# A change to a kernel

A Trainium2 kernel in raw Bass. Each change is traced through the code before it is run; then its result is given, and at the end why.

## The inputs

From the reference program:

~~~python
kernel_name = 'mk_adj_resnorm_d4_adj_64_e7ca5b'
~~~

The reference program's inputs, by name, type and shape:

~~~text
x: float32 [8192, 64]
adj: float32 [8192, 8192]
L0_gnn_t: float32 [1]
L0_gnn_B: float32 [64, 64]
L0_gnn_W1: float32 [65, 256]
L0_gnn_b1: float32 [256]
L0_gnn_W2: float32 [256, 64]
L0_gnn_b2: float32 [64]
L1_gnn_weights: float32 [4, 64, 64]
L1_gnn_bias: float32 [64]
L2_gnn_W: float32 [128, 64]
L2_gnn_b: float32 [64]
L3_gnn_weight: float32 [64, 64]
L3_gnn_bias: float32 [64]
~~~

## The kernel

This version passes the check below. Parts that the changes do not touch are left out, as marked.

~~~python
import math
from collections import namedtuple
import concourse.bass as bass
from concourse import mybir
from concourse.alu_op_type import AluOpType as ALU
Pair = namedtuple("Pair", "c k r kind I J pr opens closes first_of_block")
def block_of(k, r, NB):
    return NB - 1 - r if k % 2 else r
def sweep_groups(k, NB):
    blocks = [block_of(k, r, NB) for r in range(NB)]
    out = []
    if k == 1:
        for r in range(NB):
            single, older = ("S", r, blocks[r:]), ("P", r, blocks[:r])
            out += [single] if r == 0 else [single, older] if r < 3 else [older, single]
        return out
    if k < 5:
        order = "D2 D1 D0 D3 D4 P1 D5 P2 D6 P3 D7 P4 P5 P6 P7"
    else:
        order = "D2 D1 D0 D3 D4 P1 D5 P2 P3 D6 P4 D7 P5 P6 P7"
    for name in order.split():
        r = int(name[1:])
        out.append((name[0], r, [blocks[r]] if name[0] == "D" else blocks[:r]))
    return out
def graph_layers(nc, at, x_rows, x_cols, t_col, b_t, w1, w1_t, b1_c, w2, bias_rows, l1_w, l2_w, l3_w,
                 ident, rank_mats, drop, out):
    f32, f32r, bf16 = mybir.dt.float32, mybir.dt.float32r, mybir.dt.bfloat16
    ACT = mybir.ActivationFunctionType
    AX = mybir.AxisListType.X
    P = 128
    D = x_cols.shape[0]
    N = x_cols.shape[1]
    BLK = 1024
    NB = N // BLK
    G = N // P
    Q = BLK // P
    NP = 4
    NR = 6
    NH = 3
    NW = 4
    HALF = 512
    HID = w1.shape[1]
    HC = HID // P
    EPS = 1e-5
    L2_EPS = 1e-12
    CUT = 100
    MARK = 256
    LN2 = math.log(2.0)
    SCALE = float(2 ** (127 - CUT))
    at_off = [nc.sbuf_base]
    def place(name, shape, dt, at_byte=None):
        size = 2 if dt == bf16 else 4
        for n in shape[1:]:
            size *= n
        off = (at_off[0] + 31) // 32 * 32 if at_byte is None else at_byte
        if at_byte is None:
            at_off[0] = off + size
        return nc.alloc_sbuf_tensor_at(name, shape, dt, offset=off), off
    T, T_at = place("T", [P, G, 2, 2, D], f32r)
    SV, SV_at = place("SV", [P, N], f32)
    O, _ = place("O", [P, G, D], f32)
# ... lines 62 to 65 left out
    TT, _ = place("TT", [D, BLK], f32, UT_at)
    OT, _ = place("OT", [P, BLK], f32, UT_at)
    ST1, GS_at = place("ST1", [P, Q, 2, D], f32r)
    ST = [place("ST0", [P, Q, 2, D], f32r, UT_at)[0], ST1]
    TX, _ = place("TX", [D + 1, BLK], f32, GS_at)
    hT, hT_at = place("hT", [P, HC, BLK], f32)
    xr, _ = place("xr", [P, Q, D], f32, hT_at)
    sq, _ = place("sq", [P, Q, D], f32, hT_at + 4 * Q * D)
    xo, _ = place("xo", [P, Q, D], f32, hT_at + 8 * Q * D)
    l1w_sb, _ = place("l1w_sb", [P, 4, D], f32, hT_at)
# ... lines 76 to 83 left out
    pick1, _ = place("pick1", [P, D + 1], f32)
# ... lines 85 to 88 left out
    l2w_sb, _ = place("l2w_sb", [D + 1, 2 * D], f32)
    l2wb, _ = place("l2wb", [P, D], f32)
    l3w_sb, _ = place("l3w_sb", [D, D], f32)
    both, _ = place("both", [P, D], f32)
    rank_b, _ = place("rank_b", [P, 2, P], bf16)
    bias, _ = place("bias", [P, 4, D], f32)
    RS, _ = place("RS", [P, G], f32)
    RD, _ = place("RD", [P, G], f32)
    st1, _ = place("st1", [P, Q], f32)
    st2, _ = place("st2", [P, Q], f32)
    st3, _ = place("st3", [P, Q], f32)
    w_bias, _ = place("w_bias", [P, 1], f32)
    spare, _ = place("spare", [P, 1], f32)
    S, _ = place("S", [P, G, 2 * D], f32r, SV_at)
    block_bytes = Q * 4 * D * 4
    M, _ = place("M", [P, Q, BLK], bf16, T_at + 6 * block_bytes)
    Wf, _ = place("Wf", [P, NW, BLK], f32r, T_at + 4 * block_bytes)
    assert at_off[0] <= nc.sbuf_usable_end, (at_off, nc.sbuf_usable_end)
    sem = nc.alloc_semaphore
    raw_in = [sem(f"raw_in{s}") for s in range(NR)]
    hi_done, lo_done = sem("hi_done"), sem("lo_done")
    hi_used, pair_done = sem("hi_used"), sem("pair_done")
    sv_act, sv_dve = sem("sv_act"), sem("sv_dve")
    ut_act, ut_dve = sem("ut_act"), sem("ut_dve")
    comb_done, psf_free = sem("comb_done"), sem("psf_free")
    h_done, tanh_done = sem("h_done"), sem("tanh_done")
    x_done, tp_done, tt_done, w_done = sem("x_done"), sem("tp_done"), sem("tt_done"), sem("w_done")
    xo_done, tpx_done, tx_done = sem("xo_done"), sem("tpx_done"), sem("tx_done")
    var_ready, sd_ready = sem("var_ready"), sem("sd_ready")
    v_done, t_init, res_done = sem("v_done"), sem("t_init"), sem("res_done")
    shi_done, s_done = sem("shi_done"), sem("s_done")
    st_done = sem("st_done")
    mix_done, mix_used = sem("mix_done"), sem("mix_used")
    dve_chain, pool_chain = sem("dve_chain"), sem("pool_chain")
    c_x, c_bias = [sem(f"c_x{b}") for b in range(NB)], sem("c_bias")
    c_hid, c_rest, c_w, c_xc = sem("c_hid"), sem("c_rest"), sem("c_w"), sem("c_xc")
    pool_ready, const_ready = sem("pool_ready"), sem("const_ready")
    half = [sem(f"half{h}") for h in range(2)]
    rank_done, wt_done, weigh_done = sem("rank_done"), sem("wt_done"), sem("weigh_done")
    ot_done, rows_done, rows_used = sem("ot_done"), sem("rows_done"), sem("rows_used")
    out_ready, out_all = sem("out_ready"), sem("out_all")
    ACC = [nc.alloc_psum_tensor(f"ACC{a}", [P, BLK], f32) for a in range(2)]
    PSF = nc.alloc_psum_tensor("PSF", [P, Q, P], f32)
    PST = nc.alloc_psum_tensor("PST", [P, BLK], f32)[:]
    PSF_flat = PSF[:].rearrange("p q n -> p (q n)")
    def ph(slot):
        return slice(D * slot, D * slot + D)
    def u_slot(k):
        return (k - 1) % 2
    def cols(I):
        return slice(I * BLK, (I + 1) * BLK)
    def gs(I):
        return slice(I * Q, (I + 1) * Q)
    pairs, acc_of, group_end, row_end, group_order = [], {}, {}, {}, []
    turn = 0
    for k in range(1, 6):
        for kind, r, blocks in sweep_groups(k, NB):
            acc_of[k, kind, r] = turn % 2
            turn += 1
            for J in blocks:
                for pr in range(NP):
                    pairs.append(Pair(len(pairs), k, r, kind, block_of(k, r, NB), J, pr,
                                      J == blocks[0] and pr == 0, J == blocks[-1] and pr == NP - 1, pr == 0))
            group_order.append((k, kind, r))
            group_end[k, kind, r] = row_end[k, r] = pairs[-1].c
    n_pairs = len(pairs)
    last_use = {(p.k, p.J): p.c for p in pairs}
    n_all = n_pairs + NB * NB * NP
# ... lines 157 to 164 left out
    def due(engine, c, step, k, r):
        at_c[engine].setdefault(c, []).append((step, k, r))
    due("DVE", 8, "consts", 1, 0)
    due("PE", 12, "mix", 1, 0)
    due("DVE", 16, "mixed", 1, 0)
    due("DVE", group_end[4, "D", 1], "one", 4, 0)
    for b in range(1, NB):
        due("DVE", (b - 1) * NP, "t_init", 0, b)
    for r in range(NB):
        c = row_end[1, r] - 16
        due("PE", c, "hid0", 1, r)
# ... lines 176 to 178 left out
    for k, kind, r in group_order:
# ... lines 180 to 217 left out
        elif r < NB - 1:
# ... lines 219 to 222 left out
                due("DVE", c + 2, "sum", k, r)
            due("PE", c + 2, "comb", k, r)
            due("DVE", c + 5, "fin_a", k, r)
            due("ACT", c + 7, "root", k, r)
            due("DVE", c + 7, "fin_b", k, r)
            due("ACT", c + 10, "root", k, r)
            due("DVE", c + 10, "fin_c", k, r)
            due("PE", c + 11, "tp", k, r)
            due("ACT", c + 14, "tt", k, r)
            due("PE", c + 16, "l3w", k, r)
            due("ACT", c + 20, "s_hi", k, r)
            due("DVE", c + 19, "s_lo", k, r)
        else:
            due("DVE", c - 3, "whole", k, r)
            due("PE", c - 2, "tpx", k, r)
            due("ACT", c, "tx", k, r)
            due("DVE", c + 1, "sum", k, r)
            due("PE", c + 3, "comb", k, r)
            due("DVE", c + 7, "fin_a", k, r)
            due("ACT", c + 5, "root", k, r)
            due("DVE", c + 10, "fin_b", k, r)
            due("ACT", c + 8, "root", k, r)
            due("DVE", c + 13, "fin_c", k, r)
            due("PE", c + 11, "tp", k, r)
            due("ACT", c + 12, "tt", k, r)
            due("PE", c + 13, "l3w", k, r)
            due("ACT", c + 14, "s_hi", k, r)
            due("DVE", c + 18, "s_lo", k, r)
    for I in range(NB - 1):
        c = n_pairs + (I + 1) * NP * NB - 1
        due("ACT", c + 2, "ot", 6, I)
        due("PE", c + 4, "rows", 6, I)
        due("DVE", c + 8, "out_a", 6, I)
        due("DVE", c + 9, "out_b", 6, I)
        due("DVE", c + 10, "out_c", 6, I)
        due("DVE", c + 11, "out_d", 6, I)
    def steps(engine, c):
        return at_c[engine].get(c, ())
    def numbered(engine, *names):
        count = {}
        for c in sorted(at_c[engine]):
            for step, k, r in at_c[engine][c]:
                if step in names:
                    count[step, k, r] = len(count) + 1
        return count
    act_sv = numbered("ACT", "diag", "keep")
    dve_sv = numbered("DVE", "diag", "sum")
    act_st = numbered("ACT", "st")
    d_turn = {(k, r): n for n, (k, kind, r) in enumerate(key for key in group_order if key[1] == "D")}
    d_end = {n: group_end[k, "D", r] for (k, r), n in d_turn.items()}
    act_ut = numbered("ACT", "ut")
    dve_ut = numbered("DVE", "ut")
    combs = numbered("PE", "comb")
    psf_put = numbered("PE", "comb", "w02", "l3w")
    psf_got = numbered("DVE", "fin_a", "res", "s_lo")
    assert [key[1:] for key in psf_put] == [key[1:] for key in psf_got]
    tps, whole_no = numbered("PE", "tp"), numbered("DVE", "whole")
    pst_turn = numbered("PE", "tp", "tpx")
    def sv_kept(k, I):
        return act_sv["keep", k, block_of(k, I, NB)]
    def readers(k, kind, r):
        if k == 1:
            kept = [(sv_act, act_sv["keep", k, r])] if kind == "P" else []
            if r and group_end[k, kind, r] == row_end[k, r]:
                return kept + [(ut_dve, dve_ut["ut", k, r])]
            return kept + [(ut_act, act_ut["ut", k, r])]
        if kind == "D":
            return [(sv_act, act_sv["diag", k, r])] + ([(sv_dve, dve_sv["diag", k, r])] if r < NB - 1 else [])
        return [(sv_dve, dve_sv["sum", k, r])] + ([(sv_act, act_sv["keep", k, r])] if k < 5 else [])
# ... lines 292 to 296 left out
    out_acc = (PST, PSF_flat)
    with nc.Block() as block:
        @block.sync
        def _(sp):
            for c in range(n_all):
                if c < NB * NP and c % NP == 0:
                    g = gs(pairs[c].J)
                    sp.dma_start(O[:, g], x_rows[:, g]).then_inc(c_x[c // NP], 16)
                    if c == 0:
                        sp.dma_start(bias[:], bias_rows).then_inc(c_bias, 16)
                if c < n_pairs:
                    I, J, pr = pairs[c].I, pairs[c].J, pairs[c].pr
                else:
                    I, o = divmod(c - n_pairs, NB * NP)
                    J, pr = divmod(NB * NP - 1 - o, NP)
                s, before = c % NR, c - NR
                if 0 <= before < n_pairs:
                    sp.wait_ge(pair_done, before + 1)
                elif before >= n_pairs:
                    sp.wait_ge(half[0], 2 * (before - n_pairs) + 2)
                    sp.wait_ge(half[1], 2 * (before - n_pairs) + 2)
                sp.dma_start(raw[:, s], at[(I * NB + J) * NP + pr].rearrange(
                    "p (s i) -> p s i", s=2)).then_inc(raw_in[s], 16)
        @block.gpsimd
        def _(pool):
            for n, src in enumerate((w1_t, b1_c, t_col)):
                pool.dma_start(hb_sb[:, n, :], src).then_inc(c_hid, 16)
            for lo_p in (0, D):
                pool.dma_start(l1w_sb[lo_p:lo_p + D], l1_w).then_inc(c_rest, 16)
                pool.dma_start(l2wb[lo_p:lo_p + D], l2_w[:, D:2 * D]).then_inc(c_rest, 16)
            pool.dma_start(rank_f[:], rank_mats).then_inc(c_rest, 16)
            pool.dma_start(eye[:], ident).then_inc(c_rest, 16)
            pool.dma_start(bt_sb[:], b_t).then_inc(c_rest, 16)
            pool.dma_start(drop_sb[:], drop).then_inc(c_rest, 16)
            for dst, src in ((w1_sb[:], w1), (w2_sb[:], w2), (l2w_sb[0:D], l2_w), (l3w_sb[:], l3_w),
                             (l2w_sb[D:D + 1, 0:D], bias_rows[0:1, 2, :])):
                pool.dma_start(dst, src).then_inc(c_w, 16)
            pool.dma_start(SV[0:D, :], x_cols).then_inc(c_xc, 16)
            nc.gpsimd.memset(pick1[:], 0.0).then_inc(pool_chain, 1)
            pool.wait_ge(pool_chain, 1)
            nc.gpsimd.memset(l2w_sb[D:D + 1, D:2 * D], 0.0).then_inc(pool_chain, 1)
            pool.wait_ge(pool_chain, 2)
            for b in range(NB):
                g = gs(block_of(1, b, NB))
                nc.gpsimd.memset(T[:, g, 0, 1].bitcast(f32), 1.0)
                nc.gpsimd.memset(T[:, g, 1, 1].bitcast(f32), 0.0).then_inc(pool_ready, 1)
        @block.scalar
        def _(act):
            roots = [0]
            def split_hi(c):
                act.wait_ge(raw_in[c % NR], 16 * (c // NR + 1))
                if c >= NH:
                    act.wait_ge(hi_used, c - NH + 1)
                    act.wait_ge(lo_done, c - NH + 1)
                nc.scalar.copy(hi[:, c % NH], raw[:, c % NR]).then_inc(hi_done, 1)
            def weights(m):
                act.wait_ge(rank_done, m + 1)
                if m >= NW:
                    act.wait_ge(weigh_done, m - NW + 1)
                nc.scalar.activation(Wf[:, m % NW, :], rank_banks[m % 2], ACT.Exp, scale=-LN2,
                                     bias=w_bias[:, 0:1]).then_inc(wt_done, 1)
            def root():
                roots[0] += 1
                act.wait_ge(var_ready, roots[0])
                nc.scalar.activation(st2[:], st1[:], ACT.Sqrt).then_inc(sd_ready, 1)
            def evacuate_out(I):
                act.wait_ge(weigh_done, (I + 1) * G)
                nc.scalar.copy(OT[:], out_acc[I % 2]).then_inc(ot_done, 1)
            def step(what, k, r):
                I, u, v = block_of(k, r, NB), ph(u_slot(k)), ph(1 - u_slot(k))
                if what == "diag":
                    part = v if r < NB - 1 else slice(0, P)
                    act.wait_ge(pair_done, group_end[k, "D", r] + 1)
                    nc.scalar.copy(SV[part, cols(I)], ACC[acc_of[k, "D", r]][part, :]).then_inc(sv_act, 1)
                elif what == "st":
                    act.wait_ge(v_done, v_count[k - 1, I])
                    if k == 3:
                        act.wait_ge(pair_done, d_end[d_turn[k, r] - 2] + 1)
                        src, dst = T[:, gs(I), :, u_slot(k)], ST[d_turn[k, r] % 2][:]
                    else:
                        act.wait_ge(pair_done, last_use[k - 1, I] + 1)
                        src, dst = T[:, gs(I), 1, u_slot(k)], T[:, gs(I), 0, 1 - u_slot(k)]
                    nc.scalar.copy(dst, src.bitcast(f32)).then_inc(st_done, 1)
                elif what == "ut":
                    kind = "S" if r < 3 else "P"
                    act.wait_ge(pair_done, group_end[k, kind, r] + 1)
                    if r:
                        act.wait_ge(w_done, r)
                    nc.scalar.copy(UT[:], ACC[acc_of[k, kind, r]][:]).then_inc(ut_act, 1)
                elif what == "keep":
                    if k == 1:
                        act.wait_ge(pair_done, group_end[k, "P", r] + 1)
                    else:
                        act.wait_ge(comb_done, combs["comb", k, r])
                    nc.scalar.copy(SV[v, cols(I)], ACC[acc_of[k, "P", r]][v, :]).then_inc(sv_act, 1)
                elif what in ("tanh0", "tanh1"):
                    c = int(what[-1])
                    if c == 0:
                        act.wait_ge(mix_done, 1)
                        if r:
                            act.wait_ge(res_done, r)
                    act.wait_ge(h_done, 2 * r + c + 1)
                    nc.scalar.activation(hT[:, c, :], PST, ACT.Tanh, bias=hb_sb[:, 0, c:c + 1]).then_inc(
                        tanh_done, 1)
                elif what == "root":
                    root()
                elif what == "tt":
                    act.wait_ge(tp_done, tps["tp", k, r])
                    src = PSF_flat if (k, r) == (5, NB - 1) else PST
                    nc.scalar.copy(TT[:], src[0:D, :]).then_inc(tt_done, 1)
                elif what == "tx":
                    act.wait_ge(tpx_done, r + 1)
                    nc.scalar.copy(TX[0:D, :], PST[0:D, :]).then_inc(tx_done, 1)
                elif what == "s_hi":
                    act.wait_ge(w_done, NB + r + 1)
                    nc.scalar.activation(S[:, gs(I), 0:D], PSF[:, :, 0:D], ACT.Copy, scale=SCALE).then_inc(
                        shi_done, 1)
                elif what == "ot":
                    evacuate_out(r)
            for c in range(n_all):
                if c < n_pairs:
                    split_hi(c)
                else:
# ... lines 420 to 422 left out
                    step(*args)
            evacuate_out(NB - 1)
            nc.scalar.activation(spare[:], w_bias[:], ACT.Sqrt, scale=0.0)
            act.wait_ge(var_ready, roots[0] + 1)
            nc.scalar.activation(RD[:], RS[:], ACT.Sqrt).then_inc(sd_ready, 1)
            for I in range(NB):
                act.wait_ge(out_ready, I + 1)
                act.dma_start(out[I], O[:, gs(I), :]).then_inc(out_all, 16)
            act.wait_ge(out_all, 16 * NB)
        @block.vector
        def _(dve):
            links, roots = [0], [0]
            tt, ts = nc.vector.tensor_tensor, nc.vector.tensor_scalar
            stt, copy = nc.vector.scalar_tensor_tensor, nc.vector.tensor_copy
            a0, a1 = ph(0), ph(1)
            def link(ins):
                links[0] += 1
                ins.then_inc(dve_chain, 1)
                dve.wait_ge(dve_chain, links[0])
            def over_feats(col):
                return col.unsqueeze(2).broadcast_to([P, Q, D])
            def over_rows(row):
                return row.unsqueeze(1).broadcast_to([P, Q, D])
            def first_operand(b):
                g = gs(block_of(1, b, NB))
                dve.wait_ge(c_x[b], 16)
                link(copy(T[:, g, 0, 0], O[:, g]))
                tt(T[:, g, 1, 0], O[:, g], T[:, g, 0, 0].bitcast(f32), ALU.subtract).then_inc(t_init, 1)
                dve.wait_ge(c_bias, 16)
                dve.wait_ge(t_init, b + 1)
                link(tt(O[:, g], O[:, g], over_rows(bias[:, 0, :]), ALU.add))
            def consts():
                dve.wait_ge(c_hid, 48)
                dve.wait_ge(c_rest, 16 * 8)
                dve.wait_ge(pool_ready, 1)
                link(tt(hb_sb[:, 0, :], hb_sb[:, 0, :], hb_sb[:, 2, :], ALU.mult))
                tt(hb_sb[:, 0, :], hb_sb[:, 0, :], hb_sb[:, 1, :], ALU.add)
                copy(rank_b[:], rank_f[:])
                copy(pick1[a0, 0:D], bt_sb[:])
# ... lines 462 to 470 left out
                nc.vector.memset(w_bias[:], -LN2 * (127 - CUT + MARK))
                ts(comb4[:], l1w_sb[:, 3, :], 2.0, None, ALU.mult).then_inc(const_ready, 1)
            def split_lo(c):
                p = pairs[c]
                dve.wait_ge(hi_done, c + 1)
                tt(lo[:, c % NR], raw[:, c % NR], hi[:, c % NH].bitcast(f32), ALU.subtract).then_inc(lo_done, 1)
            def count(m):
# ... lines 478 to 482 left out
                for h in range(2):
# ... lines 484 to 487 left out
                    else:
                        dve.wait_ge(half[h], m)
                        ins = stt(M[:, (m + 1) % Q, part], src, 0.0, M[:, m % Q, part], ALU.not_equal, ALU.add)
                    ins.then_inc(half[h], 1)
            def row_sums():
                link(nc.vector.tensor_reduce(st1[:], xr[:], AX, ALU.add))
            def centre():
                row_sums()
                link(stt(xr[:], over_feats(st1[:]), -1.0 / D, xr[:], ALU.mult, ALU.add))
                link(tt(sq[:], xr[:], xr[:], ALU.mult))
                link(nc.vector.tensor_reduce(st1[:], sq[:], AX, ALU.add))
                ts(st1[:], st1[:], 1.0 / D, EPS, ALU.mult, ALU.add).then_inc(var_ready, 1)
            def rooted():
                roots[0] += 1
                dve.wait_ge(sd_ready, roots[0])
            def scale():
                rooted()
                link(nc.vector.reciprocal(st3[:], st2[:]))
                return tt(xr[:], xr[:], over_feats(st3[:]), ALU.mult)
            def write_v(k, I, src):
                dst = T[:, gs(I), :, 1 - u_slot(k)]
                if k == 1:
                    dst, src = dst[:, :, :, 0:D - 1], src[:, :, 0:D - 1]
                link(copy(dst[:, :, 0], src))
                return tt(dst[:, :, 1], src, dst[:, :, 0].bitcast(f32), ALU.subtract)
            def fin_a(k, r, I):
                g, f0, f1 = gs(I), PSF[:, :, 0:D], PSF[:, :, D:2 * D]
                dve.wait_ge(comb_done, combs["comb", k, r])
                if k == 1:
                    link(copy(RS[:, g], PSF[:, :, D]))
                    link(tt(sq[:], PST[:, 0:Q * D].rearrange("p (q d) -> p q d", q=Q), over_feats(RS[:, g]),
                            ALU.mult))
                    tt(xr[:], f0, sq[:], ALU.subtract).then_inc(psf_free, 1)
                    dve.wait_ge(psf_free, psf_put["comb", k, r])
                    link(tt(xr[:], xr[:], O[:, g, :], ALU.add))
                    centre()
                elif k == 2:
                    write_v(k, I, f0).then_inc(v_done, 1)
                    tt(O[:, g, :], O[:, g, :], f1, ALU.add).then_inc(psf_free, 1)
                elif k == 3:
                    link(tt(xr[:], f0, xo[:], ALU.subtract))
                    write_v(k, I, xr[:]).then_inc(v_done, 1)
                    tt(O[:, g, :], O[:, g, :], f1, ALU.add).then_inc(psf_free, 1)
                elif k == 4:
                    tt(xr[:], f0, O[:, g, :], ALU.add).then_inc(psf_free, 1)
                    dve.wait_ge(psf_free, psf_put["comb", k, r])
                    centre()
                else:
                    link(tt(sq[:], f1, over_feats(RD[:, g]), ALU.mult))
                    if r:
                        dve.wait_ge(tp_done, tps["tp", k, r - 1])
                    tt(xr[:], f0, sq[:], ALU.add).then_inc(psf_free, 1)
                    dve.wait_ge(psf_free, psf_put["comb", k, r])
                    link(stt(sq[:], xr[:], 0.0, xr[:], ALU.max, ALU.mult))
                    nc.vector.tensor_reduce(st1[:], sq[:], AX, ALU.add).then_inc(var_ready, 1)
            def fin_b(k, I):
                if k == 5:
                    rooted()
                    link(ts(st3[:], st2[:], L2_EPS, None, ALU.max))
                    link(nc.vector.reciprocal(st3[:], st3[:]))
                    link(stt(xr[:], xr[:], 0.0, over_feats(st3[:]), ALU.max, ALU.mult))
                    link(tt(xr[:], xr[:], xo[:], ALU.add))
                    centre()
                else:
                    ins = scale()
                    if k == 1:
                        ins.then_inc(x_done, 1)
                        dve.wait_ge(x_done, block_of(1, I, NB) + 1)
                    else:
                        link(ins)
                    write_v(k, I, xr[:]).then_inc(v_done, 1)
            def step(what, k, r):
                I, u = block_of(k, r, NB), ph(u_slot(k))
                g = gs(I)
# ... lines 562 to 565 left out
                elif what == "mixed":
                    dve.wait_ge(mix_done, 1)
                    copy(comb2[:], PSF[:, 0, :]).then_inc(mix_used, 1)
                elif what == "one":
                    dve.wait_ge(pair_done, group_end[3, "D", NB - 1] + 1)
                    nc.vector.memset(TX[D:D + 1, :], 1.0)
                elif what == "ut":
                    kind = "P" if r < 3 else "S"
                    dve.wait_ge(ut_act, act_ut["ut", k, r])
                    if kind == "P":
                        dve.wait_ge(sv_act, act_sv["keep", k, r])
                    dve.wait_ge(pair_done, group_end[k, kind, r] + 1)
                    tt(UT[:], UT[:], ACC[acc_of[k, kind, r]][:], ALU.add).then_inc(ut_dve, 1)
                elif what == "diag":
                    dve.wait_ge(pair_done, group_end[k, "D", r] + 1)
                    dve.wait_ge(sv_act, sv_kept(k - 1, I))
                    tt(SV[u, cols(I)], SV[u, cols(I)], ACC[acc_of[k, "D", r]][u, :], ALU.add).then_inc(sv_dve, 1)
                elif what == "sum":
                    part = u if k < 5 else slice(0, P)
                    dve.wait_ge(pair_done, group_end[k, "P", r] + 1)
                    dve.wait_ge(sv_act, act_sv["diag", k, r])
                    if r < NB - 1:
                        dve.wait_ge(sv_dve, dve_sv["diag", k, r])
                    tt(SV[part, cols(I)], SV[part, cols(I)], ACC[acc_of[k, "P", r]][part, :], ALU.add).then_inc(
                        sv_dve, 1)
                elif what == "whole":
                    dve.wait_ge(v_done, v_count[1 if k == 3 else 4, I])
                    src = T[:, g, :, 1 if k == 3 else 0].bitcast(f32)
                    ins = tt(xo[:], src[:, :, 0], src[:, :, 1], ALU.add)
                    if k == 5:
                        ins.then_inc(xo_done, 1)
                    else:
                        link(ins)
                        link(copy(xo[:, :, D - 1], RS[:, g]))
                elif what == "fin_a":
                    fin_a(k, r, I)
                elif what == "fin_b":
                    fin_b(k, I)
                elif what == "fin_c":
                    link(scale())
                    copy(O[:, g, :], xr[:]).then_inc(x_done, 1)
                elif what == "res":
                    link(ts(RD[:, g], RS[:, g], 1.0, 1.0, ALU.add, ALU.max))
                    nc.vector.reciprocal(RD[:, g], RD[:, g])
                    copy(RS[:, g], xr[:, :, D - 1])
                    dve.wait_ge(w_done, r + 1)
                    tt(O[:, g, :], xr[:], PSF[:, :, 0:D], ALU.add).then_inc(psf_free, 1)
                    dve.wait_ge(psf_free, psf_put["w02", k, r])
                    tt(O[:, g, :], O[:, g, :], over_rows(bias[:, 1, :]), ALU.add).then_inc(res_done, 1)
                elif what == "s_lo":
                    dve.wait_ge(shi_done, r + 1)
                    stt(S[:, g, D:2 * D], PSF[:, :, 0:D], SCALE, S[:, g, 0:D].bitcast(f32), ALU.mult,
                        ALU.subtract).then_inc(s_done, 1)
                    dve.wait_ge(s_done, r + 1)
                    dve.sem_inc(psf_free, 1)
                elif what == "out_a":
                    out_a(r)
                elif what == "out_b":
                    out_b(r)
                elif what == "out_c":
                    out_c(r)
                elif what == "out_d":
                    out_d(r)
            def out_a(I):
                dve.wait_ge(rows_done, I + 1)
                tt(xr[:], out_acc[I % 2][:, 0:Q * D].rearrange("p (q d) -> p q d", q=Q), O[:, gs(I), :],
                   ALU.add).then_inc(rows_used, 1)
                dve.wait_ge(rows_used, I + 1)
                link(tt(xr[:], xr[:], over_rows(bias[:, 3, :]), ALU.add))
            def out_b(I):
                row_sums()
                link(stt(O[:, gs(I), :], over_feats(st1[:]), -1.0 / D, xr[:], ALU.mult, ALU.add))
            def out_c(I):
                link(tt(sq[:], O[:, gs(I), :], O[:, gs(I), :], ALU.mult))
            def out_d(I):
                link(nc.vector.tensor_reduce(RS[:, gs(I)], sq[:], AX, ALU.add))
            first_operand(0)
            for c in range(n_all):
                if c < n_pairs:
                    split_lo(c)
# ... lines 646 to 648 left out
                for args in steps("DVE", c):
                    step(*args)
            out_a(NB - 1)
            out_b(NB - 1)
            out_c(NB - 1)
            out_d(NB - 1)
            ts(RS[:], RS[:], 1.0 / D, EPS, ALU.mult, ALU.add).then_inc(var_ready, 1)
            rooted()
            link(nc.vector.reciprocal(RD[:], RD[:]))
            for I in range(NB):
                tt(O[:, gs(I), :], O[:, gs(I), :], over_feats(RD[:, gs(I)]), ALU.mult).then_inc(out_ready, 1)
        @block.tensor
        def _(pe):
            mm = nc.tensor.matmul
            def open_acc(key):
                before = held_before[key]
                if before is not None:
                    for counter, n in readers(*before):
                        pe.wait_ge(counter, n)
            def operand_there(p):
                if p.k == 1:
                    if p.r == 0:
                        pe.wait_ge(t_init, p.c // NP + 1)
                        pe.wait_ge(pool_ready, p.c // NP + 1)
                    elif p.kind == "P":
                        pe.wait_ge(v_done, v_count[1, p.J])
                elif p.kind == "D" or p.k == 5:
                    pe.wait_ge(st_done, act_st["st", p.k, block_of(p.k, p.J, NB)])
                else:
                    pe.wait_ge(v_done, v_count[p.k, p.J])
            def multiply(p):
                k, key = p.k, (p.k, p.kind, p.r)
# ... lines 681 to 706 left out
            def transpose(dst, src):
                for q in range(Q):
                    last = mm(dst[0:D, q * P:(q + 1) * P], src[:, q, :], eye[:], start=True, stop=True)
                return last
            def pst_free(what, r):
                for (name, k, row), n in pst_turn.items():
                    if n == pst_turn[what, 5, r] - 1:
                        if name == "tp":
                            pe.wait_ge(tt_done, tps[name, k, row])
                        else:
                            pe.wait_ge(tx_done, row + 1)
            def step(what, k, r):
                I = block_of(k, r, NB)
# ... lines 720 to 804 left out
            def weigh(m):
                I, o = divmod(m, G)
                g = G - 1 - o
                if I == 0 and o % Q == 0:
                    pe.wait_ge(s_done, o // Q + 1)
                if o == 0 and I >= 2:
                    pe.wait_ge(rows_used, I - 1)
                pe.wait_ge(wt_done, m + 1)
                for h in range(2):
                    part = slice(h * HALF, (h + 1) * HALF)
                    ins = mm(out_acc[I % 2][:, part], S[:, g, :], Wf[:, m % NW, part], start=o == 0, stop=o == G - 1)
                ins.then_inc(weigh_done, 1)
            def rows_out(I):
                pe.wait_ge(ot_done, I + 1)
                for q in range(Q):
                    last = mm(out_acc[I % 2][:, q * D:(q + 1) * D], OT[:, q * P:(q + 1) * P], both[:],
                              start=True, stop=True)
                last.then_inc(rows_done, 1)
            for p in pairs:
                multiply(p)
                for args in steps("PE", p.c):
# ... lines 826 to 836 left out
                    for args in steps("PE", n_pairs + m // 2):
# ... lines 838 to 841 left out
_INS = ["at", "x_rows", "x_cols", "t_col", "b_t", "w1", "w1_t", "b1_c", "w2", "bias_rows", "l1_w", "l2_w",
        "l3_w", "ident", "rank_mats", "drop"]
def lay_out(x, adj, L0_gnn_t, L0_gnn_B, L0_gnn_W1, L0_gnn_b1, L0_gnn_W2, L0_gnn_b2, L1_gnn_weights,
            L1_gnn_bias, L2_gnn_W, L2_gnn_b, L3_gnn_weight, L3_gnn_bias):
    import numpy as np
    P, BLK = 128, 1024
    c = np.ascontiguousarray
    x, adj = np.asarray(x), np.asarray(adj)
    N, D = x.shape
    NB, Q = N // BLK, BLK // P
    w1 = np.asarray(L0_gnn_W1)
    HID = w1.shape[1]
# ... lines 854 to 857 left out
    return {
# ... lines 859 to 875 left out
        "drop": c(np.tile(drop, (1, 2))),
    }
def build(nc, arrays, N, D):
    args = [nc.dram_tensor(f"in_{n}", arrays[n].shape, mybir.dt.float32, kind="ExternalInput").ap() for n in _INS]
    out = nc.dram_tensor("out_0", (N // 1024, 128, 8, D), mybir.dt.float32, kind="ExternalOutput").ap()
    graph_layers(nc, *args, out)
def kernel(**inputs):
    import numpy as np
    import concourse.bacc as bacc
    from concourse.bass_utils import run_bass_kernel_spmd
    arrays = lay_out(**inputs)
    N, D = inputs["x"].shape
    nc = bacc.Bacc("TRN2", target_bir_lowering=False, num_devices=1)
    build(nc, arrays, N, D)
    r = run_bass_kernel_spmd(nc, [{f"in_{n}": a for n, a in arrays.items()}], core_ids=[0])
    return np.ascontiguousarray(np.asarray(r.results[0]["out_0"]).transpose(0, 2, 1, 3)).reshape(N, D)
~~~

## The check

Each version is built for the chip and then run in the instruction-level simulator with its race detector on. The run must end, and the outputs must be finite and agree with the reference within bounds. A version can fail by a data race, a semaphore race, a deadlock, NaN or inf, wrong values, a read of memory that it has not written, or a refusal by the build. The simulator fills memory that was never written with NaN and refuses most reads of bytes that still belong to an earlier tile.

## Change 1, to the kernel above

~~~diff
--- before.py
+++ after.py
@@ -118,6 +118,7 @@
     v_done, t_init, res_done = sem("v_done"), sem("t_init"), sem("res_done")
     shi_done, s_done = sem("shi_done"), sem("s_done")
     st_done = sem("st_done")
+    relu_done, sq_done, cen_done, keep_done = sem("relu_done"), sem("sq_done"), sem("cen_done"), sem("keep_done")
     mix_done, mix_used = sem("mix_done"), sem("mix_used")
     dve_chain, pool_chain = sem("dve_chain"), sem("pool_chain")
     c_x, c_bias = [sem(f"c_x{b}") for b in range(NB)], sem("c_bias")
@@ -126,7 +127,7 @@
     half = [sem(f"half{h}") for h in range(2)]
     rank_done, wt_done, weigh_done = sem("rank_done"), sem("wt_done"), sem("weigh_done")
     ot_done, rows_done, rows_used = sem("ot_done"), sem("rows_done"), sem("rows_used")
-    out_ready, out_all = sem("out_ready"), sem("out_all")
+    out_ready, out_all, out_last = sem("out_ready"), sem("out_all"), sem("out_last")
     ACC = [nc.alloc_psum_tensor(f"ACC{a}", [P, BLK], f32) for a in range(2)]
     PSF = nc.alloc_psum_tensor("PSF", [P, Q, P], f32)
     PST = nc.alloc_psum_tensor("PST", [P, BLK], f32)[:]
@@ -169,7 +170,7 @@
     due("DVE", 16, "mixed", 1, 0)
     due("DVE", group_end[4, "D", 1], "one", 4, 0)
     for b in range(1, NB):
-        due("DVE", (b - 1) * NP, "t_init", 0, b)
+        due("DVE", b * NP - 2, "t_init", 0, b)
     for r in range(NB):
         c = row_end[1, r] - 16
         due("PE", c, "hid0", 1, r)
@@ -223,15 +224,21 @@
                 due("DVE", c + 2, "sum", k, r)
             due("PE", c + 2, "comb", k, r)
             due("DVE", c + 5, "fin_a", k, r)
-            due("ACT", c + 7, "root", k, r)
-            due("DVE", c + 7, "fin_b", k, r)
-            due("ACT", c + 10, "root", k, r)
-            due("DVE", c + 10, "fin_c", k, r)
-            due("PE", c + 11, "tp", k, r)
-            due("ACT", c + 14, "tt", k, r)
-            due("PE", c + 16, "l3w", k, r)
-            due("ACT", c + 20, "s_hi", k, r)
-            due("DVE", c + 19, "s_lo", k, r)
+            due("ACT", c + 8, "relu", k, r)
+            due("DVE", c + 7, "length", k, r)
+            due("ACT", c + 9, "root", k, r)
+            due("DVE", c + 9, "fin_b1", k, r)
+            due("DVE", c + 10, "fin_b2", k, r)
+            due("ACT", c + 13, "square", k, r)
+            due("DVE", c + 12, "fin_b3", k, r)
+            due("ACT", c + 14, "root", k, r)
+            due("DVE", c + 14, "fin_c", k, r)
+            due("PE", c + 14, "tp", k, r)
+            due("ACT", c + 17, "keep_x", k, r)
+            due("ACT", c + 18, "tt", k, r)
+            due("PE", c + 18, "l3w", k, r)
+            due("ACT", c + 22, "s_hi", k, r)
+            due("DVE", c + 21, "s_lo", k, r)
         else:
             due("DVE", c - 3, "whole", k, r)
             due("PE", c - 2, "tpx", k, r)
@@ -239,23 +246,35 @@
             due("DVE", c + 1, "sum", k, r)
             due("PE", c + 3, "comb", k, r)
             due("DVE", c + 7, "fin_a", k, r)
-            due("ACT", c + 5, "root", k, r)
-            due("DVE", c + 10, "fin_b", k, r)
-            due("ACT", c + 8, "root", k, r)
-            due("DVE", c + 13, "fin_c", k, r)
-            due("PE", c + 11, "tp", k, r)
-            due("ACT", c + 12, "tt", k, r)
-            due("PE", c + 13, "l3w", k, r)
-            due("ACT", c + 14, "s_hi", k, r)
-            due("DVE", c + 18, "s_lo", k, r)
+            due("ACT", c + 5, "relu", k, r)
+            due("DVE", c + 9, "length", k, r)
+            due("ACT", c + 7, "root", k, r)
+            due("DVE", c + 11, "fin_b1", k, r)
+            due("DVE", c + 12, "fin_b2", k, r)
+            due("ACT", c + 10, "square", k, r)
+            due("DVE", c + 14, "fin_b3", k, r)
+            due("ACT", c + 12, "root", k, r)
+            due("DVE", c + 16, "fin_c", k, r)
+            due("PE", c + 14, "tp", k, r)
+            due("ACT", c + 15, "keep_x", k, r)
+            due("ACT", c + 15, "tt", k, r)
+            due("PE", c + 16, "l3w", k, r)
+            due("ACT", c + 17, "s_hi", k, r)
+            due("DVE", c + 21, "s_lo", k, r)
     for I in range(NB - 1):
         c = n_pairs + (I + 1) * NP * NB - 1
+        due("DVE", c - 2, "out_z", 6, I)
         due("ACT", c + 2, "ot", 6, I)
         due("PE", c + 4, "rows", 6, I)
         due("DVE", c + 8, "out_a", 6, I)
-        due("DVE", c + 9, "out_b", 6, I)
-        due("DVE", c + 10, "out_c", 6, I)
-        due("DVE", c + 11, "out_d", 6, I)
+        due("ACT", c + 6, "out_sq", 6, I)
+        due("DVE", c + 10, "out_d", 6, I)
+    c = n_pairs + (NB - 1) * NP * NB - 1
+    due("DVE", c + 11, "out_var", 6, NB - 1)
+    due("ACT", c + 9, "out_root", 6, NB - 1)
+    for I in range(NB - 1):
+        due("DVE", c + 14 + 2 * I, "out_scale", 6, I)
+    due("DVE", n_all - 2, "out_z", 6, NB - 1)
     def steps(engine, c):
         return at_c[engine].get(c, ())
     def numbered(engine, *names):
@@ -268,6 +287,7 @@
     act_sv = numbered("ACT", "diag", "keep")
     dve_sv = numbered("DVE", "diag", "sum")
     act_st = numbered("ACT", "st")
+    squares = numbered("ACT", "relu", "square", "out_sq")
     d_turn = {(k, r): n for n, (k, kind, r) in enumerate(key for key in group_order if key[1] == "D")}
     d_end = {n: group_end[k, "D", r] for (k, r), n in d_turn.items()}
     act_ut = numbered("ACT", "ut")
@@ -302,8 +322,6 @@
                 if c < NB * NP and c % NP == 0:
                     g = gs(pairs[c].J)
                     sp.dma_start(O[:, g], x_rows[:, g]).then_inc(c_x[c // NP], 16)
-                    if c == 0:
-                        sp.dma_start(bias[:], bias_rows).then_inc(c_bias, 16)
                 if c < n_pairs:
                     I, J, pr = pairs[c].I, pairs[c].J, pairs[c].pr
                 else:
@@ -319,6 +337,15 @@
                     "p (s i) -> p s i", s=2)).then_inc(raw_in[s], 16)
         @block.gpsimd
         def _(pool):
+            nc.gpsimd.memset(pick1[:], 0.0).then_inc(pool_chain, 1)
+            pool.wait_ge(pool_chain, 1)
+            nc.gpsimd.memset(l2w_sb[D:D + 1, D:2 * D], 0.0).then_inc(pool_chain, 1)
+            pool.wait_ge(pool_chain, 2)
+            def constant_column(b):
+                g = gs(block_of(1, b, NB))
+                nc.gpsimd.memset(T[:, g, 0, 1].bitcast(f32), 1.0)
+                nc.gpsimd.memset(T[:, g, 1, 1].bitcast(f32), 0.0).then_inc(pool_ready, 1)
+            constant_column(0)
             for n, src in enumerate((w1_t, b1_c, t_col)):
                 pool.dma_start(hb_sb[:, n, :], src).then_inc(c_hid, 16)
             for lo_p in (0, D):
@@ -331,18 +358,17 @@
             for dst, src in ((w1_sb[:], w1), (w2_sb[:], w2), (l2w_sb[0:D], l2_w), (l3w_sb[:], l3_w),
                              (l2w_sb[D:D + 1, 0:D], bias_rows[0:1, 2, :])):
                 pool.dma_start(dst, src).then_inc(c_w, 16)
+            for b in range(1, NB):
+                constant_column(b)
+            pool.wait_ge(pair_done, NP)
             pool.dma_start(SV[0:D, :], x_cols).then_inc(c_xc, 16)
-            nc.gpsimd.memset(pick1[:], 0.0).then_inc(pool_chain, 1)
-            pool.wait_ge(pool_chain, 1)
-            nc.gpsimd.memset(l2w_sb[D:D + 1, D:2 * D], 0.0).then_inc(pool_chain, 1)
-            pool.wait_ge(pool_chain, 2)
-            for b in range(NB):
-                g = gs(block_of(1, b, NB))
-                nc.gpsimd.memset(T[:, g, 0, 1].bitcast(f32), 1.0)
-                nc.gpsimd.memset(T[:, g, 1, 1].bitcast(f32), 0.0).then_inc(pool_ready, 1)
+            for I in range(NB - 1):
+                pool.wait_ge(out_ready, I + 1)
+                pool.dma_start(out[I], O[:, gs(I), :]).then_inc(out_all, 16)
         @block.scalar
         def _(act):
             roots = [0]
+            act.dma_start(bias[:], bias_rows).then_inc(c_bias, 16)
             def split_hi(c):
                 act.wait_ge(raw_in[c % NR], 16 * (c // NR + 1))
                 if c >= NH:
@@ -359,6 +385,10 @@
                 roots[0] += 1
                 act.wait_ge(var_ready, roots[0])
                 nc.scalar.activation(st2[:], st1[:], ACT.Sqrt).then_inc(sd_ready, 1)
+            def out_root(part):
+                roots[0] += 1
+                act.wait_ge(var_ready, roots[0])
+                nc.scalar.activation(RD[:, part], RS[:, part], ACT.Sqrt).then_inc(sd_ready, 1)
             def evacuate_out(I):
                 act.wait_ge(weigh_done, (I + 1) * G)
                 nc.scalar.copy(OT[:], out_acc[I % 2]).then_inc(ot_done, 1)
@@ -411,8 +441,24 @@
                     act.wait_ge(w_done, NB + r + 1)
                     nc.scalar.activation(S[:, gs(I), 0:D], PSF[:, :, 0:D], ACT.Copy, scale=SCALE).then_inc(
                         shi_done, 1)
+                elif what == "relu":
+                    act.wait_ge(psf_free, psf_put["comb", k, r])
+                    nc.scalar.activation(xr[:], xr[:], ACT.Relu).then_inc(relu_done, 1)
+                    act.wait_ge(relu_done, r + 1)
+                    nc.scalar.activation(sq[:], xr[:], ACT.Square).then_inc(sq_done, 1)
+                elif what == "square":
+                    act.wait_ge(cen_done, r + 1)
+                    nc.scalar.activation(sq[:], xr[:], ACT.Square).then_inc(sq_done, 1)
+                elif what == "keep_x":
+                    act.wait_ge(x_done, tps["tp", k, r])
+                    nc.scalar.copy(O[:, gs(I), :], xr[:]).then_inc(keep_done, 1)
                 elif what == "ot":
                     evacuate_out(r)
+                elif what == "out_sq":
+                    act.wait_ge(rows_used, r + 1)
+                    nc.scalar.activation(sq[:], O[:, gs(r), :], ACT.Square).then_inc(sq_done, 1)
+                elif what == "out_root":
+                    out_root(slice(0, r * Q))
             for c in range(n_all):
                 if c < n_pairs:
                     split_hi(c)
@@ -423,12 +469,11 @@
                     step(*args)
             evacuate_out(NB - 1)
             nc.scalar.activation(spare[:], w_bias[:], ACT.Sqrt, scale=0.0)
-            act.wait_ge(var_ready, roots[0] + 1)
-            nc.scalar.activation(RD[:], RS[:], ACT.Sqrt).then_inc(sd_ready, 1)
-            for I in range(NB):
-                act.wait_ge(out_ready, I + 1)
-                act.dma_start(out[I], O[:, gs(I), :]).then_inc(out_all, 16)
-            act.wait_ge(out_all, 16 * NB)
+            out_root(slice((NB - 1) * Q, G))
+            act.wait_ge(out_ready, NB)
+            act.dma_start(out[NB - 1], O[:, gs(NB - 1), :]).then_inc(out_last, 16)
+            act.wait_ge(out_last, 16)
+            act.wait_ge(out_all, 16 * (NB - 1))
         @block.vector
         def _(dve):
             links, roots = [0], [0]
@@ -455,6 +500,15 @@
                 dve.wait_ge(c_hid, 48)
                 dve.wait_ge(c_rest, 16 * 8)
                 dve.wait_ge(pool_ready, 1)
+                dve.wait_ge(c_w, 80)
+                nc.vector.tensor_reduce(st1[:, 0:4], l1w_sb[:], AX, ALU.add)
+                nc.vector.tensor_reduce(st3[:, 0:2], bias[:, 1:4:2, :], AX, ALU.add)
+                link(nc.vector.tensor_reduce(st3[0:D, 2:3], l3w_sb[:], AX, ALU.add))
+                stt(bias[:, 1:4:2, :], st3[:, 0:2].unsqueeze(2).broadcast_to([P, 2, D]), -1.0 / D,
+                    bias[:, 1:4:2, :], ALU.mult, ALU.add)
+                stt(l3w_sb[:], st3[0:D, 2:3].broadcast_to([D, D]), -1.0 / D, l3w_sb[:], ALU.mult, ALU.add)
+                link(stt(l1w_sb[:], st1[:, 0:4].unsqueeze(2).broadcast_to([P, 4, D]), -1.0 / D, l1w_sb[:],
+                         ALU.mult, ALU.add))
                 link(tt(hb_sb[:, 0, :], hb_sb[:, 0, :], hb_sb[:, 2, :], ALU.mult))
                 tt(hb_sb[:, 0, :], hb_sb[:, 0, :], hb_sb[:, 1, :], ALU.add)
                 copy(rank_b[:], rank_f[:])
@@ -491,10 +545,13 @@
                     ins.then_inc(half[h], 1)
             def row_sums():
                 link(nc.vector.tensor_reduce(st1[:], xr[:], AX, ALU.add))
-            def centre():
+            def less_means():
                 row_sums()
-                link(stt(xr[:], over_feats(st1[:]), -1.0 / D, xr[:], ALU.mult, ALU.add))
+                return stt(xr[:], over_feats(st1[:]), -1.0 / D, xr[:], ALU.mult, ALU.add)
+            def variance():
                 link(tt(sq[:], xr[:], xr[:], ALU.mult))
+                mean_squares()
+            def mean_squares():
                 link(nc.vector.tensor_reduce(st1[:], sq[:], AX, ALU.add))
                 ts(st1[:], st1[:], 1.0 / D, EPS, ALU.mult, ALU.add).then_inc(var_ready, 1)
             def rooted():
@@ -520,7 +577,8 @@
                     tt(xr[:], f0, sq[:], ALU.subtract).then_inc(psf_free, 1)
                     dve.wait_ge(psf_free, psf_put["comb", k, r])
                     link(tt(xr[:], xr[:], O[:, g, :], ALU.add))
-                    centre()
+                    link(less_means())
+                    variance()
                 elif k == 2:
                     write_v(k, I, f0).then_inc(v_done, 1)
                     tt(O[:, g, :], O[:, g, :], f1, ALU.add).then_inc(psf_free, 1)
@@ -531,31 +589,21 @@
                 elif k == 4:
                     tt(xr[:], f0, O[:, g, :], ALU.add).then_inc(psf_free, 1)
                     dve.wait_ge(psf_free, psf_put["comb", k, r])
-                    centre()
+                    variance()
                 else:
                     link(tt(sq[:], f1, over_feats(RD[:, g]), ALU.mult))
                     if r:
                         dve.wait_ge(tp_done, tps["tp", k, r - 1])
+                        dve.wait_ge(keep_done, r)
                     tt(xr[:], f0, sq[:], ALU.add).then_inc(psf_free, 1)
-                    dve.wait_ge(psf_free, psf_put["comb", k, r])
-                    link(stt(sq[:], xr[:], 0.0, xr[:], ALU.max, ALU.mult))
-                    nc.vector.tensor_reduce(st1[:], sq[:], AX, ALU.add).then_inc(var_ready, 1)
             def fin_b(k, I):
-                if k == 5:
-                    rooted()
-                    link(ts(st3[:], st2[:], L2_EPS, None, ALU.max))
-                    link(nc.vector.reciprocal(st3[:], st3[:]))
-                    link(stt(xr[:], xr[:], 0.0, over_feats(st3[:]), ALU.max, ALU.mult))
-                    link(tt(xr[:], xr[:], xo[:], ALU.add))
-                    centre()
+                ins = scale()
+                if k == 1:
+                    ins.then_inc(x_done, 1)
+                    dve.wait_ge(x_done, block_of(1, I, NB) + 1)
                 else:
-                    ins = scale()
-                    if k == 1:
-                        ins.then_inc(x_done, 1)
-                        dve.wait_ge(x_done, block_of(1, I, NB) + 1)
-                    else:
-                        link(ins)
-                    write_v(k, I, xr[:]).then_inc(v_done, 1)
+                    link(ins)
+                write_v(k, I, xr[:]).then_inc(v_done, 1)
             def step(what, k, r):
                 I, u = block_of(k, r, NB), ph(u_slot(k))
                 g = gs(I)
@@ -601,9 +649,22 @@
                     fin_a(k, r, I)
                 elif what == "fin_b":
                     fin_b(k, I)
+                elif what == "length":
+                    dve.wait_ge(sq_done, squares["relu", k, r])
+                    nc.vector.tensor_reduce(st1[:], sq[:], AX, ALU.add).then_inc(var_ready, 1)
+                elif what == "fin_b1":
+                    rooted()
+                    link(ts(st3[:], st2[:], L2_EPS, None, ALU.max))
+                    link(nc.vector.reciprocal(st3[:], st3[:]))
+                    link(tt(xr[:], xr[:], over_feats(st3[:]), ALU.mult))
+                    link(tt(xr[:], xr[:], xo[:], ALU.add))
+                elif what == "fin_b2":
+                    less_means().then_inc(cen_done, 1)
+                elif what == "fin_b3":
+                    dve.wait_ge(sq_done, squares["square", k, r])
+                    mean_squares()
                 elif what == "fin_c":
-                    link(scale())
-                    copy(O[:, g, :], xr[:]).then_inc(x_done, 1)
+                    scale().then_inc(x_done, 1)
                 elif what == "res":
                     link(ts(RD[:, g], RS[:, g], 1.0, 1.0, ALU.add, ALU.max))
                     nc.vector.reciprocal(RD[:, g], RD[:, g])
@@ -618,27 +679,35 @@
                         ALU.subtract).then_inc(s_done, 1)
                     dve.wait_ge(s_done, r + 1)
                     dve.sem_inc(psf_free, 1)
+                elif what == "out_z":
+                    out_z(r)
                 elif what == "out_a":
                     out_a(r)
-                elif what == "out_b":
-                    out_b(r)
-                elif what == "out_c":
-                    out_c(r)
                 elif what == "out_d":
+                    dve.wait_ge(sq_done, squares["out_sq", k, r])
                     out_d(r)
+                elif what == "out_var":
+                    out_var(slice(0, r * Q))
+                elif what == "out_scale":
+                    if r == 0:
+                        done = slice(0, (NB - 1) * Q)
+                        rooted()
+                        link(nc.vector.reciprocal(RD[:, done], RD[:, done]))
+                    out_scale(r)
+            def out_z(I):
+                if I == 0:
+                    dve.wait_ge(keep_done, NB)
+                link(tt(O[:, gs(I), :], O[:, gs(I), :], over_rows(bias[:, 3, :]), ALU.add))
             def out_a(I):
                 dve.wait_ge(rows_done, I + 1)
-                tt(xr[:], out_acc[I % 2][:, 0:Q * D].rearrange("p (q d) -> p q d", q=Q), O[:, gs(I), :],
+                tt(O[:, gs(I), :], out_acc[I % 2][:, 0:Q * D].rearrange("p (q d) -> p q d", q=Q), O[:, gs(I), :],
                    ALU.add).then_inc(rows_used, 1)
-                dve.wait_ge(rows_used, I + 1)
-                link(tt(xr[:], xr[:], over_rows(bias[:, 3, :]), ALU.add))
-            def out_b(I):
-                row_sums()
-                link(stt(O[:, gs(I), :], over_feats(st1[:]), -1.0 / D, xr[:], ALU.mult, ALU.add))
-            def out_c(I):
-                link(tt(sq[:], O[:, gs(I), :], O[:, gs(I), :], ALU.mult))
             def out_d(I):
                 link(nc.vector.tensor_reduce(RS[:, gs(I)], sq[:], AX, ALU.add))
+            def out_var(part):
+                ts(RS[:, part], RS[:, part], 1.0 / D, EPS, ALU.mult, ALU.add).then_inc(var_ready, 1)
+            def out_scale(I):
+                tt(O[:, gs(I), :], O[:, gs(I), :], over_feats(RD[:, gs(I)]), ALU.mult).then_inc(out_ready, 1)
             first_operand(0)
             for c in range(n_all):
                 if c < n_pairs:
@@ -649,14 +718,13 @@
                 for args in steps("DVE", c):
                     step(*args)
             out_a(NB - 1)
-            out_b(NB - 1)
-            out_c(NB - 1)
+            dve.wait_ge(rows_used, NB)
+            link(tt(sq[:], O[:, gs(NB - 1), :], O[:, gs(NB - 1), :], ALU.mult))
             out_d(NB - 1)
-            ts(RS[:], RS[:], 1.0 / D, EPS, ALU.mult, ALU.add).then_inc(var_ready, 1)
+            out_var(gs(NB - 1))
             rooted()
-            link(nc.vector.reciprocal(RD[:], RD[:]))
-            for I in range(NB):
-                tt(O[:, gs(I), :], O[:, gs(I), :], over_feats(RD[:, gs(I)]), ALU.mult).then_inc(out_ready, 1)
+            link(nc.vector.reciprocal(RD[:, gs(NB - 1)], RD[:, gs(NB - 1)]))
+            out_scale(NB - 1)
         @block.tensor
         def _(pe):
             mm = nc.tensor.matmul
~~~

### Trace

1. The diff in order.
- New semaphores `relu_done`, `sq_done`, `cen_done`, `keep_done`, `out_last`.
- `first_operand(b)` moves from DVE slot `(b-1)*NP` to `b*NP-2`.
- k=5 schedule: `root/fin_b/root/fin_c` becomes relu, length, root, fin_b1..b3, square, root, fin_c, with `keep_x` on ACT.
- Output schedule: `out_z`, `out_sq`, `out_var`, `out_root`, `out_scale`.
- `squares` numbering is added.
- `bias` DMA moves from SP to ACT.
- Pool: memsets first, `SV` DMA behind `pair_done >= NP`, and seven output DMAs.
- `consts` centres `l1w_sb`, `l3w_sb` and bias rows 1 and 3.
- `centre` is split; k=4 loses its mean removal.
- `O` is now written by ACT, and `out_a` works in place.

2. Sizes: the orders name D0..D7, so NB=8, and Q=8, G=64, NP=4. `ph` with two slots on 128 partitions gives D=64.

3. Start-up. Can PE reach pair 4b before DVE slot 4b-2? PE waits `t_init >= b+1` there. At slot 4b-2 DVE needs hi of pair 4b-2, for which ACT needs `hi_used >= 4b-4`, so PE pair 4b-5. SP issues the `O` DMA for b after waiting at most `pair_done >= 4b-6`. For b=1 the DMA has no wait; for b=7 it needs 22 pairs and DVE sits at slot 26. No cycle.

4. Pool. `constant_column(0)` follows both chained memsets, so `pool_ready >= 1` still covers `pick1` before `copy(pick1[a0, 0:D]...)`. Columns 1..7 come before `pool.wait_ge(pair_done, NP)`; pairs 0..3 need only `t_init` and `pool_ready` 1. `c_w` counts five DMAs, 80, all issued before that wait, so `consts` cannot hang on it. Readers of `c_xc` are in omitted lines; the counter still belongs to this one DMA.

5. `consts`. `c_rest` is 4+4 DMAs, 128, the value waited for. `l1w_sb` is filled in both halves, and `bias` was awaited in `first_operand(0)`. Two reduces precede the linked third; the Vector queue is strict FIFO by the Trainium skill's queue description, and the link wait stands before the consumers. The second group also ends with a link. Shapes: `1:4:2` selects two rows, with [P,2] and [P,4] sums and [D,1] for l3w. PE reads follow `const_ready`, incremented later; the exact mix wait is left out.

6. Is the k=4 mean really zero? `res` forms O from normalised `xr`, the w02 product and bias row 1; k=2 and k=3 add `f1`; k=4 adds `f0` through `comb4`, made from centred `l1w_sb`. The other combination matrices are formed in lines partly left out, after the inserted centring. Subtracting a row mean over output features commutes with multiplication on the input side, so the sum has zero mean. The same holds for `S` from centred `l3w_sb`, bias row 3 and the normalised `O`.

7. k=5 rows below 7. ACT may run three slots ahead of DVE. Relative to c: fin_a D5, relu A8, length D7, root A9, fin_b1 D9, fin_b2 D10, square A13, fin_b3 D12, root A14, fin_c D14, keep A17. DVE waits ACT at most one slot ahead (D7 on A8, D12 on A13), and ACT never waits for a later DVE slot. tp P14, tt A18, l3w P18, s_hi A22, s_lo D21 also fit.

8. PSF order. Row ends inside k=5 are 11, 23, 35, 47, 67, 91, 115, 143. PE order: comb0 13, comb1 25, l3w0 29, comb2 37, l3w1 41, comb3 49, l3w2 53, l3w3 65, comb4 69. DVE: 16, 28, 32, 40, 44, 52, 56, 68, 72. The orders agree, so the assert holds. Row 6 ends its s_hi at 137, before 144.

9. Row 7. ACT waits DVE two slots later (A5 on D7, A7 on D9, A10 on D12, A12 on D14); DVE waits ACT four or more back (D9 on A5, D16 on A12, D21 on A17). The removed schedule had the same extremes: A5 on D7, and D18 on A14. tp P14 on D16 matches P11 on D13. `weigh` needs `s_done` 8 at m=56, about PE slot 28, against DVE slot 20.

10. Sharing of `xr` and `sq`. Relu waits `psf_free`, raised by the very instruction that reads `sq` and writes `xr`. Square waits `relu_done`. Length waits `sq_done`, thus both. The second Square waits `cen_done`, raised after DVE's read of `sq`. The next row's write of `xr` waits `tp_done` and `keep_done, r`. Its write of `sq` follows `fin_b3`, which waited. `st1` is rewritten only after `rooted()` or `sq_done`.

11. Could `xo` be overwritten early? `fin_b1` reads it at c+9, the next row ends at c+12, and its `whole` slot is in omitted lines. The printed last-row form, c-3, would land on c+9, but row 7 is 28 slots from row 6; if the others use it too, row r's step is appended first. The unseen slot cannot be charged as a fault.

12. `keep_x` waits `x_done` at the tp ordinal and writes `O`. `out_z(0)` waits `keep_done >= 8`, covering all blocks.

13. Output. out_a D8 raises `rows_used`; out_sq A6 waits it (+2), out_d D10 waits A6 (4). The next Square waits the next `rows_used`, which follows the previous `out_d` link. out_d(6) is slot 233, out_var 234, out_root A232, scales 237 to 249, out_z(7) 254. Root slices are 0:56 and 56:64, disjoint.

14. Stores. Pool waits `out_ready` I+1 for seven blocks; ACT waits 8, stores block 7, then waits `out_last` 16 and `out_all` 112. The partial sums on `out_all` are never waited for.

15. Weighing: no printed line fails. The riskiest new access is the ACT copy of `xr` into `O` against the next row's overwrite, closed by `dve.wait_ge(keep_done, r)`. The residue is the hidden `whole` slot and the hidden weight preparation. The forecast is a pass.

Verdict before the run: it passes the check (chance of passing: 81 in 100).

### Result

The version passed the check. It also gave the right result on a Trainium2 chip.

## Why change 1 passed

A near version failed with a semaphore race:

~~~text
SemaphoreRace: Activation (I-7951) increments semaphore 165:out_all from 112 to 128 and is not ordered after Pool (I-30968)'s wait for it >= 112, which can be met by Pool (I-2567) (incremented it to 16), Pool (I-2569) (incremented it to 32), Pool (I-2571) (incremented it to 48), Pool (I-2573) (incremented it to 64), Pool (I-2575) (incremented it to 80), Pool (I-2577) (incremented it to 96), Pool (I-2579) (incremented it to 112) and also by Pool (I-2569) (incremented it to 32), Pool (I-2571) (incremented it to 48), Pool (I-2573) (incremented it to 64), Pool (I-2575) (incremented it to 80), Pool (I-2577) (incremented it to 96), Pool (I-2579) (incremented it to 112) and this update: on hardware [cut]
~~~

From that version to this one:

~~~diff
--- before.py
+++ after.py
@@ -128,5 +128,5 @@
     rank_done, wt_done, weigh_done = sem("rank_done"), sem("wt_done"), sem("weigh_done")
     ot_done, rows_done, rows_used = sem("ot_done"), sem("rows_done"), sem("rows_used")
-    out_ready, out_all = sem("out_ready"), sem("out_all")
+    out_ready, out_all, out_last = sem("out_ready"), sem("out_all"), sem("out_last")
     ACC = [nc.alloc_psum_tensor(f"ACC{a}", [P, BLK], f32) for a in range(2)]
     PSF = nc.alloc_psum_tensor("PSF", [P, Q, P], f32)
@@ -472,6 +472,7 @@
             out_root(slice((NB - 1) * Q, G))
             act.wait_ge(out_ready, NB)
-            act.dma_start(out[NB - 1], O[:, gs(NB - 1), :]).then_inc(out_all, 16)
-            act.wait_ge(out_all, 16 * NB)
+            act.dma_start(out[NB - 1], O[:, gs(NB - 1), :]).then_inc(out_last, 16)
+            act.wait_ge(out_last, 16)
+            act.wait_ge(out_all, 16 * (NB - 1))
         @block.vector
         def _(dve):
~~~

The easiest place to break was completion counting for the output stores. Pool now issues seven with `pool.dma_start(out[I], O[:, gs(I), :]).then_inc(out_all, 16)`, 7 × 16 = 112, and ACT issues the eighth. In the passing version the eighth counts on its own semaphore, `.then_inc(out_last, 16)`. So only Pool's stores raise `out_all`, and both `act.wait_ge(out_last, 16)` and `act.wait_ge(out_all, 16 * (NB - 1))` ask for a full total.

The near version put the eighth store on `out_all` too. The message names a Pool wait for >= 112. Seven Pool increments can meet it, or six of them plus the Activation one, leaving one Pool store unfinished. ACT's own `act.wait_ge(out_all, 16 * NB)`, 128, was a full total and is not what the message names. No printed Pool line waits on `out_all`, so I-30968 is likely a wait added at the end of Pool's stream.

The rule comes from the message, and the Trainium skill's DMA page agrees: where DMAs in flight share a semaphore, another's increments can fill the count. Before the change ACT issued all eight stores and waited for 128, so one engine both issued them and waited for the total.

The trace in hindsight. The forecast was right. Step 14 decided the matter in part: it recorded `out_last` 16 and `out_all` 112 with Pool as the only issuer of the seven, but did not ask what a shared counter would allow, and step 15 called the `keep_done` copy the riskiest access instead. The slot numbers of steps 8, 9 and 13 recount correctly. Steps 6 and 11 rested on left-out lines (the combination matrices, the `whole` slot of the earlier rows). The pass settles both doubts for this version: the values agree with the reference and no race on `xo` was reported, and the chip's result was right.

To carry over. When stores that one engine issued are split over two, check that no wait on a shared DMA semaphore, including one at the end of an engine's stream, can be met by an increment of the other engine that it does not count; such an increment makes no semaphore race with that wait if it is ordered after the wait or after the increments that the wait counts. Where it is ordered after neither, one remedy is to give each issuer its own semaphore and wait for its full total.
